# A change to a kernel

A Trainium2 kernel in raw Bass. Each change is traced through the code before it is run; then its result is given, and at the end why.

## The inputs

From the reference program:

~~~python
kernel_name = 'mk_gnn_preln_d4_gnn_r64_5a35c5'
~~~

The reference program's inputs, by name, type and shape:

~~~text
x: float32 [10000, 512]
src: int32 [5000]
dst: int32 [5000]
edge_attr_128: float32 [5000, 128]
edge_type_8: int32 [5000]
edge_weight: float32 [5000]
L0_gnn_W1: float32 [640, 1280]
L0_gnn_b1: float32 [1280]
L0_gnn_W2: float32 [1280, 1280]
L0_gnn_b2: float32 [1280]
L0_gnn_W3: float32 [1792, 640]
L0_gnn_b3: float32 [640]
L0_gnn_W4: float32 [640, 512]
L0_gnn_b4: float32 [512]
L1_gnn_W: float32 [512, 512]
L1_gnn_a_src: float32 [8, 64]
L1_gnn_a_dst: float32 [8, 64]
L1_gnn_et_emb: float32 [8, 8]
L1_gnn_ln_gamma: float32 [512]
L1_gnn_ln_beta: float32 [512]
L2_gnn_W: float32 [512, 512]
L2_gnn_b: float32 [512]
L3_gnn_W_gcn: float32 [512, 128]
L3_gnn_b_gcn: float32 [128]
L3_gnn_W_fc: float32 [512, 128]
L3_gnn_b_fc: float32 [512]
~~~

## The kernel

This version passes the check below. Parts that the changes do not touch are left out, as marked.

~~~python
import concourse.bass as bass
from concourse import mybir
from contextlib import ExitStack
F32 = mybir.dt.float32
F32R = mybir.dt.float32r
I32 = mybir.dt.int32
U32 = mybir.dt.uint32
U16 = mybir.dt.uint16
ALU = mybir.AluOpType
ACT = mybir.ActivationFunctionType
P = 128
NODES = 10000
EDGES = 5000
F = 512
FE = 128
IN = F + FE
HID = 2 * IN
KF = F // P
KI = IN // P
KH = HID // P
HEADS = 8
HD = F // HEADS
GW = F // 2
HALF = IN // 2
GROUP = 4
NEW = P - 1
ET = 40
EG = ET // GROUP
ER = EG // 2
NT = 80
NG = NT // GROUP
NR = NG // 2
ROWS_E = ET * P
ROWS_N = NT * P
ROWS_T = ROWS_E + ET
EPS = 1e-5
XW = F + 4
FAR = 1.0e6
assert ET * NEW >= EDGES and NT * P >= NODES and (ET - 1) * NEW < EDGES
def group_rows(table, g, cols):
    return table[bass.ds(g * (GROUP * P), GROUP * P), 0:cols].rearrange("(j p) f -> p j f", p=P)
def tiles(x, width=F):
    return [x[:, i // GROUP, i % GROUP, 0:width] for i in range(2 * GROUP)]
def over(ap, shape):
    return ap.broadcast_to(shape)
def layer_norm_stats(dve, rows, st, steps, base, var_ready):
    for i, row in enumerate(rows):
        dve.bn_stats(st["raw"][:, i, :], row).then_inc(steps, 1)
    dve.wait_ge(steps, base + len(rows))
    dve.sem_inc(st["go"], 1)
    for i in range(len(rows)):
        dve.bn_aggr(st["mv"][:, i, :], st["raw"][:, i, :]).then_inc(var_ready, 1)
def layer_norm_std(act, st, eps):
    return act.activation(st["std"][:, :], st["mv"][:, :, 1], ACT.Sqrt, bias=eps[:, 0:1])
def layer_norm_scale(dve, st, steps, base, norm_ready, times=None):
    dve.reciprocal(st["rstd"][:, :], st["std"][:, :]).then_inc(steps, 1)
    dve.wait_ge(steps, base)
    if times is not None:
        dve.tensor_tensor(st["rstd"][:, :], st["rstd"][:, :], times, ALU.mult).then_inc(steps, 1)
        dve.wait_ge(steps, base + 1)
    dve.scalar_tensor_tensor(out=st["shift"][:, :], in0=st["mv"][:, :, 0], scalar=-1.0, in1=st["rstd"][:, :],
# ... lines 62 to 74 left out
    def sem(self, name):
        self.sems.append(self.nc.alloc_semaphore(name))
        return self.sems[-1]
# ... lines 78 to 87 left out
def split_on_act(act, raw, hi, loaded, count, hi_done):
    act.wait_ge(loaded, count)
# ... lines 90 to 93 left out
def three(pe, out, a, b, first, last):
# ... lines 95 to 97 left out
    return pe.matmul(out, al, bh, start=False, stop=last)
def prepare(nc, core, a, keep, l0):
    sem = core.sem
# ... lines 101 to 111 left out
    with ExitStack() as st:
# ... lines 113 to 117 left out
        last = sb("last", [P, ET])
# ... lines 119 to 146 left out
        def blocks(engine, body):
            with engine.Fori(0, KH // 2 - 1) as it:
# ... lines 149 to 152 left out
        with nc.Block() as block:
# ... lines 154 to 224 left out
            def _(dve):
# ... lines 226 to 241 left out
                step(dve.tensor_tensor(last[:, :], dst_i[:, :], nxt_i[:, :], ALU.not_equal))
                step(dve.tensor_tensor(val[:, :], last[:, :], slot_i[:, :], ALU.mult))
# ... lines 244 to 247 left out
                step(dve.tensor_tensor(val2[:, :], last[:, :], move[:, :], ALU.mult))
# ... lines 249 to 293 left out
                with dve.Fori(0, KH // 2 - 1) as it:
# ... lines 295 to 361 left out
def layer0_edges(nc, core, a, keep, l0, T0):
    sem = core.sem
    idx_staged, go = sem("b_idx"), sem("b_go")
    x_loaded = [sem("b_x0"), sem("b_x1")]
    attr_loaded = [sem("b_attr0"), sem("b_attr1")]
    dve_init = sem("b_init")
    ln_step, var_ready, std_ready, norm_ready, h_ready = (sem("b_" + n) for n in ("lnstep", "var", "std", "norm", "h"))
# ... lines 369 to 376 left out
    with ExitStack() as st:
# ... lines 378 to 397 left out
        with nc.Block() as block:
            @block.gpsimd
            def _(pool):
                with pool.Fori(0, ER + 1) as r:
# ... lines 402 to 405 left out
                    for i in range(2 * GROUP):
                        pool.indirect_dma_start(X[:, i // GROUP, i % GROUP, :], None, a["x"][:, :],
                                                bass.IndirectOffsetOnAxis(idx[:, i:i + 1], 0),
                                                bounds_check=NODES - 1, oob_is_err=False).then_inc(x_loaded[i // GROUP], 16)
                    pool.wait_ge(x_loaded[0], r * 64 + 64)
                    pool.wait_ge(x_loaded[1], r * 64 + 64)
                    pool.sem_inc(go, 1)
            @block.sync
            def _(sp):
                for b in range(2):
                    sp.dma_start(attr[:, b, :, :], a["attr_win"][:, b, :, :]).then_inc(attr_loaded[b], 16)
                with sp.Fori(0, ER) as r:
# ... lines 418 to 425 left out
                for b in range(2):
                    sp.wait_ge(attr_loaded[b], 16 * (ER + 1))
            @block.scalar
            def _(act):
# ... lines 430 to 437 left out
                def norm(r):
# ... lines 439 to 460 left out
                def edge_rows(r, t):
                    nr, nb, during, last = turn_plan(r, t)
# ... lines 463 to 474 left out
                    transposed(nr, nb, last)
                act.wait_ge(dve_init, 4)
                norm(0)
                transposed(0, 0, range(KI))
                with act.Fori(0, ER) as r:
# ... lines 480 to 495 left out
            def _(dve):
# ... lines 497 to 501 left out
                def norm(r):
                    dve.wait_ge(x_loaded[0], r * 64 + 64)
                    dve.wait_ge(x_loaded[1], r * 64 + 64)
# ... lines 505 to 530 left out
                def edge_rows(r, t):
                    nr, nb, during, last = turn_plan(r, t)
# ... lines 533 to 545 left out
                    transposed(nr, nb, last)
                norm(0)
                transposed(0, 0, range(KI))
                with dve.Fori(0, ER) as r:
# ... lines 550 to 554 left out
                    for m in range(KH):
# ... lines 556 to 559 left out
                        if m == 4:
                            norm(r + 1)
# ... lines 562 to 565 left out
            def _(pe):
# ... lines 567 to 588 left out
                def second(r, b, j):
                    t = 4 * b + j
                    nr, nb, during, last = turn_plan(r, t)
# ... lines 592 to 603 left out
                    transpose(nr, nb, last)
# ... lines 605 to 616 left out
                with pe.Fori(0, ER) as r:
# ... lines 618 to 629 left out
def layer0_nodes(nc, core, a, keep, T0, x1):
    sem = core.sem
    w3_loaded, w_loaded, w_hi, w_lo, init = sem("c_w3"), sem("c_w"), sem("c_whi"), sem("c_wlo"), sem("c_init")
    x_loaded = [sem("c_x0"), sem("c_x1")]
# ... lines 634 to 636 left out
    ln_step, var_ready, std_ready, norm_ready, h_ready = (sem("c_" + n) for n in ("lnstep", "var", "std", "norm", "h"))
# ... lines 638 to 642 left out
    GT = 2 * GROUP
    with ExitStack() as st:
# ... lines 645 to 662 left out
        with nc.Block() as block:
            @block.sync
            def _(sp):
                def load(g, b):
                    sp.dma_start(X[:, b, :, :], group_rows(a["x"], g, F)).then_inc(x_loaded[b], 16)
# ... lines 668 to 686 left out
                with sp.Fori(0, NR - 2) as r:
# ... lines 688 to 695 left out
                for r in (NR - 2, NR - 1):
                    sp.wait_ge(tp_ready, r * TPR + 2 * KF)
                    for b in range(2):
                        if r == NR - 1:
                            load(b, b)
                        elif b:
                            load_last(X, b, x_loaded)
# ... lines 703 to 712 left out
                for b in range(2):
                    sp.wait_ge(stored[b], 16 * NR)
                    sp.wait_ge(x_loaded[b], 16 * (NR + 1) + 32 * b)
            @block.gpsimd
            def _(pool):
# ... lines 718 to 721 left out
                def round_(r, late):
                    pool.tensor_copy(idx[:, :], keep["slot"][:, bass.ds(r * GT, GT)]).then_inc(idx_staged, 1)
                    pool.wait_ge(idx_staged, r + 1)
                    pool.wait_ge(u_out, r * (2 * GT) + 4)
                    pool.sem_inc(go, 1)
                    for i in range(GT):
                        pool.indirect_dma_start(G[:, i // GROUP, i % GROUP, :], None, T0[:, :],
                                                bass.IndirectOffsetOnAxis(idx[:, i:i + 1], 0),
                                                bounds_check=ROWS_E - 1, oob_is_err=False).then_inc(run_loaded[i // GROUP], 16)
                    for b in range(2):
                        pool.wait_ge(res_loaded[b], r * 16 + (16 + late * b))
                        pool.tensor_tensor(XB[:, b, :, :], XB[:, b, :, :], over(b4[:, :].unsqueeze(1), [P, GROUP, F]),
                                           ALU.add).then_inc(res_ready, 1)
                    for b in range(2):
                        pool.wait_ge(run_loaded[b], r * 64 + 64)
                    pool.sem_inc(go, 1)
                with pool.Fori(0, NR - 1) as r:
                    round_(r, 0)
                round_(NR - 1, 32)
            @block.scalar
            def _(act):
# ... lines 743 to 767 left out
                with act.Fori(0, NR) as r:
# ... lines 769 to 778 left out
            def _(dve):
                def stats(r, late, first):
                    if first % GROUP == 0:
                        b = first // GROUP
                        dve.wait_ge(x_loaded[b], r * 16 + (16 + late * b))
# ... lines 784 to 820 left out
                def round_(r, late):
                    for j in range(GROUP):
                        add_run(r, 0, j)
                    for j in range(GROUP):
                        add_run(r, 1, j)
                        hidden(r, 0, Z_SLOT[j])
                        stats(r + 1, late, 2 * j)
                    for j in range(GROUP):
                        if j == 0:
                            scale(r + 1)
                        add_residual(r, 0, j)
                        hidden(r, 1, Z_SLOT[j])
                    for j in range(GROUP):
                        add_residual(r, 1, j)
                        turned_rows(r + 1, (2 * j, 2 * j + 1))
# ... lines 836 to 841 left out
                with dve.Fori(0, NR - 2) as r:
                    round_(r, 0)
                for r in (NR - 2, NR - 1):
                    round_(r, 32)
            @block.tensor
            def _(pe):
# ... lines 848 to 889 left out
                with pe.Fori(0, NR) as r:
# ... lines 891 to 901 left out
def layer1_messages(nc, core, a, keep, x1, msg, logit):
    sem = core.sem
# ... lines 904 to 906 left out
    x_loaded = [sem("d_x0"), sem("d_x1")]
    ln_step, var_ready, std_ready, norm_ready, h_ready = (sem("d_" + n) for n in ("lnstep", "var", "std", "norm", "h"))
# ... lines 909 to 913 left out
    with ExitStack() as st:
# ... lines 915 to 931 left out
        with nc.Block() as block:
# ... lines 933 to 943 left out
            def _(pool):
                pool.memset(diag[:, :, :, :], 0.0).then_inc(diag_set, 1)
                def gather(g, b, before, turned):
                    pool.wait_ge(x_loaded[b], before)
# ... lines 948 to 954 left out
                    for i in range(2 * GROUP):
                        pool.indirect_dma_start(X[:, b, i // GROUP, i % GROUP, :], None, x1[:, :],
                                                bass.IndirectOffsetOnAxis(idx[:, b, i:i + 1], 0),
                                                bounds_check=ROWS_N - 1, oob_is_err=False).then_inc(x_loaded[b], 16)
# ... lines 959 to 961 left out
                with pool.Fori(0, ER) as r:
                    gather(r * 2 + 1, 1, r * 128, r * 16)
                    gather(r * 2 + 2, 0, r * 128 + 128, r * 16 + 8)
                pool.wait_ge(x_loaded[0], 128 * (ER + 1))
                pool.wait_ge(x_loaded[1], 128 * ER)
                pool.sem_inc(go, 1)
            @block.scalar
            def _(act):
# ... lines 970 to 998 left out
                with act.Fori(0, ER) as r:
# ... lines 1000 to 1021 left out
            def _(dve):
                def stats(b, q, loaded):
                    if q == 0:
                        dve.wait_ge(x_loaded[b], loaded)
# ... lines 1026 to 1067 left out
                with dve.Fori(0, ER) as r:
# ... lines 1069 to 1084 left out
            def _(pe):
# ... lines 1086 to 1117 left out
                with pe.Fori(0, ER) as r:
# ... lines 1119 to 1143 left out
def layer1_softmax(nc, core, a, keep, logit, match):
    sem = core.sem
    loaded, same_ready, turned, flat, fwd_done, bwd_done, shifted, exped, back, out_done = (
        sem("s_" + n) for n in ("loaded", "same", "turned", "flat", "fwd", "bwd", "shift", "exp", "back", "out"))
    built = sem("s_built")
    with ExitStack() as st:
# ... lines 1150 to 1157 left out
        with nc.Block() as block:
            @block.sync
            def _(sp):
                sp.dma_start(ids[:, :], a["dst_flat"].broadcast_to([HEADS, ROWS_E])).then_inc(loaded, 16)
# ... lines 1162 to 1181 left out
            def _(dve):
# ... lines 1183 to 1188 left out
                dve.wait_ge(loaded, 16)
# ... lines 1190 to 1199 left out
def layer1_sums(nc, core, a, keep, msg, prob, match, T1):
    sem = core.sem
# ... lines 1202 to 1206 left out
    with ExitStack() as st:
# ... lines 1208 to 1217 left out
        with nc.Block() as block:
            @block.sync
            def _(sp):
                with sp.Fori(0, EG) as g:
# ... lines 1222 to 1229 left out
            def _(act):
                with act.Fori(0, EG) as g:
# ... lines 1232 to 1237 left out
            def _(pool):
                pool.wait_ge(init, 1)
                with pool.Fori(0, EG) as g:
# ... lines 1241 to 1250 left out
            def _(dve):
# ... lines 1252 to 1271 left out
                def group(g, last):
                    for j in range(GROUP):
                        if j < GROUP - 2:
                            split(g, j + 2)
                        elif not last:
# ... lines 1277 to 1280 left out
                with dve.Fori(0, EG - 1) as g:
# ... lines 1282 to 1314 left out
def layer1_nodes(nc, core, a, keep, x1, T1, x2):
    sem = core.sem
    w_loaded, init, idx_staged, go = sem("n_w"), sem("n_init"), sem("n_idx"), sem("n_go")
    x_loaded = [sem("n_x0"), sem("n_x1")]
    run_loaded = [sem("n_g0"), sem("n_g1")]
    ln_step, var_ready, std_ready, norm_ready, h_ready = (sem("n_" + n) for n in ("lnstep", "var", "std", "norm", "h"))
    ln2_step, var2_ready, std2_ready, norm2_ready, n_ready = (sem("n2_" + n) for n in ("lnstep", "var", "std", "norm", "n"))
    res_ready, added, times_gamma, out_ready = sem("n_res"), sem("n_added"), sem("n_gamma"), sem("n_out")
    stored = sem("n_stored")
    GT = 2 * GROUP
    with ExitStack() as st:
# ... lines 1326 to 1333 left out
        def rounds(engine, body):
            with engine.Fori(0, NR // 2 - 1) as q:
                for rb in range(2):
                    body(q, rb, True, True)
            body(NR // 2 - 1, 0, True, False)
            body(NR // 2 - 1, 1, False, False)
        def following(q, rb):
            return (q, 1) if rb == 0 else (q + 1, 0)
        with nc.Block() as block:
            @block.sync
            def _(sp):
                sp.dma_start(gamma[:, :], a["L1_gnn_ln_gamma"].rearrange("(o n) -> o n", o=1).broadcast_to([P, F])).then_inc(w_loaded, 16)
                sp.dma_start(beta[:, :], a["L1_gnn_ln_beta"].rearrange("(o n) -> o n", o=1).broadcast_to([P, F])).then_inc(w_loaded, 16)
                def load(q, rb):
                    for b in range(2):
                        sp.dma_start(X[:, rb, b, :, :], group_rows(x1, q * 4 + (2 * rb + b), F)).then_inc(x_loaded[rb], 16)
                def body(q, rb, one_more, two_more):
                    for b in range(2):
                        sp.wait_ge(out_ready, q * 16 + (8 * rb + 4 * b + 4))
                        sp.dma_start(group_rows(x2, q * 4 + (2 * rb + b), XW), O[:, b, :, :]).then_inc(stored, 16)
                    if two_more:
                        load(q + 1, rb)
# ... lines 1356 to 1360 left out
            def _(pool):
# ... lines 1362 to 1364 left out
                def gather(q, rb):
                    r = q * 2 + rb
# ... lines 1367 to 1369 left out
                    for i in range(GT):
                        pool.indirect_dma_start(G[:, rb, i // GROUP, i % GROUP, :], None, T1[:, :],
                                                bass.IndirectOffsetOnAxis(idx[:, i:i + 1], 0),
                                                bounds_check=ROWS_T - 1, oob_is_err=False).then_inc(run_loaded[rb], 16)
                    pool.wait_ge(run_loaded[rb], q * 128 + 128)
                    pool.sem_inc(go, 1)
                def body(q, rb, one_more, two_more):
                    r = q * 2 + rb
                    pool.wait_ge(h_ready, r * GT + GT)
                    pool.sem_inc(go, 1)
                    for b in range(2):
                        pool.tensor_tensor(X[:, rb, b, :, :], X[:, rb, b, :, :], over(beta[:, :].unsqueeze(1), [P, GROUP, F]),
                                           ALU.add).then_inc(res_ready, 1)
                    if one_more:
                        pool.wait_ge(out_ready, r * GT)
                        pool.sem_inc(go, 1)
                        gather(*following(q, rb))
# ... lines 1387 to 1389 left out
            def _(act):
                def norm1(q, rb):
                    r = q * 2 + rb
# ... lines 1393 to 1396 left out
                    for i in range(GT):
                        relu_norm(act, H[:, i // GROUP, i % GROUP, :], X[:, rb, i // GROUP, i % GROUP, :], one, i).then_inc(h_ready, 1)
                def body(q, rb, one_more, two_more):
                    r = q * 2 + rb
# ... lines 1401 to 1403 left out
                    for i in range(GT):
                        g = G[:, rb, i // GROUP, i % GROUP, :]
                        act.activation(g, g, ACT.Identity, bias=two["shift"][:, i:i + 1],
                                       scale=two["rstd"][:, i:i + 1]).then_inc(n_ready, 1)
                    if one_more:
                        norm1(*following(q, rb))
# ... lines 1410 to 1412 left out
            def _(dve):
                dve.wait_ge(w_loaded, 32)
                def stats1(q, rb, rows):
                    if 0 in rows:
                        dve.wait_ge(x_loaded[rb], q * 32 + 32)
                    for i in rows:
                        dve.bn_stats(one["raw"][:, i, :], X[:, rb, i // GROUP, i % GROUP, :]).then_inc(ln_step, 1)
                def mean1(q, rb):
                    r = q * 2 + rb
# ... lines 1422 to 1425 left out
                def scale1(q, rb):
                    r = q * 2 + rb
                    dve.wait_ge(std_ready, r + 1)
                    layer_norm_scale(dve, one, ln_step, r * 9 + 9, norm_ready)
                def body(q, rb, one_more, two_more):
                    r = q * 2 + rb
                    sums = [G[:, rb, i // GROUP, i % GROUP, :] for i in range(GT)]
                    dve.wait_ge(run_loaded[rb], q * 128 + 128)
# ... lines 1434 to 1442 left out
                    if one_more:
                        nxt = following(q, rb)
# ... lines 1445 to 1452 left out
                    layer_norm_scale(dve, two, ln2_step, r * 9 + 9, norm2_ready)
                    if one_more:
                        stats1(*nxt, (3, 4, 5, 6, 7))
                        mean1(*nxt)
                    dve.wait_ge(stored, r * 32)
                    dve.tensor_copy(O[:, :, :, F:XW].rearrange("p b j c -> p (b j) c"),
                                    over(keep["dis"][:, bass.ds(r * GT, GT)].unsqueeze(2), [P, GT, XW - F])).then_inc(times_gamma, 1)
                    for i in range(GT + 1):
                        if i < GT:
                            dve.wait_ge(n_ready, r * GT + (i + 1))
                            dve.tensor_tensor(sums[i], sums[i], gamma[:, :], ALU.mult).then_inc(times_gamma, 1)
                        if i == GT - 1 and one_more:
                            scale1(*nxt)
                        if i:
                            if (i - 1) % GROUP == 0:
                                dve.wait_ge(res_ready, r * 2 + ((i - 1) // GROUP + 1))
                            dve.wait_ge(times_gamma, r * 9 + (i + 1))
                            dve.tensor_tensor(O[:, (i - 1) // GROUP, (i - 1) % GROUP, 0:F], sums[i - 1],
                                              X[:, rb, (i - 1) // GROUP, (i - 1) % GROUP, :], ALU.add).then_inc(out_ready, 1)
                stats1(0, 0, range(GT))
                mean1(0, 0)
                scale1(0, 0)
                rounds(dve, body)
# ... lines 1476 to 1482 stand in the diff
    stored = [sem(f"f_st{b}") for b in range(GROUP)]
    RS = 2
    GT = 2 * GROUP
    W = XW
    HW = W // 2
    with ExitStack() as st:
        sb = lambda n, s, d=F32: core.sb(st, "f_" + n, s, d)
        X = sb("X", [P, ET, XW])
        stt = core.stats(st, "f")
        zeros = sb("zeros", [P, HW])
        heads = sb("heads", [P, ET, ET], F32R)
        Yh, Yl = sb("Yh", [P, GROUP, W], F32R), sb("Yl", [P, GROUP, W], F32R)
        T = sb("T", [P, GROUP, W])
        s = core.ps(st, "f_s_ps", [P, 2 * RS, 512])
        c = core.ps(st, "f_c_ps", [P, 2, 512])
        def tile(r, i, width=F):
            return X[:, bass.ds(r * GT + i, 1), 0:width].rearrange("p o f -> p (o f)")
        with nc.Block() as block:
            @block.sync
            def _(sp):
                with sp.Fori(0, EG) as g:
                    for j in range(GROUP):
                        for h in range(2):
                            sp.wait_ge(t_out[h], g * GROUP + (j + 1 + RS))
                        sp.dma_start(T2[bass.ds((g * GROUP + j) * P, P), :], T[:, j, 0:F + 2]).then_inc(stored[j], 16)
                for h in range(2):
                    sp.wait_ge(t_out[h], ET + 1 + RS)
                sp.dma_start(T2[ROWS_E:ROWS_T, :], T[0:ET, 0, 0:F + 2]).then_inc(stored[0], 16)
                for j in range(GROUP):
                    sp.wait_ge(stored[j], 16 * EG + (16 if j == 0 else 0))
# ... lines 1513 to 1524 stand in the diff
                    relu_norm(act, tile(r, i), tile(r, i), stt, i).then_inc(h_ready, 1)
                def root(r):
                    act.wait_ge(var_ready, r * GT + GT)
                    layer_norm_std(act, stt, keep["eps"]).then_inc(std_ready, 1)
                    act.wait_ge(norm_ready, r + 1)
                def split(r, i):
                    act.wait_ge(h_ready, r * GT + (i + 1))
                    act.wait_ge(masked, r + (i // GT + 1))
                    act.wait_ge(row_ready, r * GT + (i + 1))
                    act.copy(Yh[:, i % GROUP, :], tile(r, i, W)).then_inc(y_hi, 1)
                def out(r, i):
                    j = i % GROUP
                    act.wait_ge(sum_ready, r * GT + (i + 1))
                    act.wait_ge(stored[j], r * 32 + 16 * (i // GROUP))
                    act.copy(T[:, j, HW:W], s[:, 2 * (i % RS) + 1, 0:HW]).then_inc(t_out[1], 1)
                def round_(r, last):
                    for i in range(GT):
                        if not (last and i >= GT - 2):
                            split(r, i + 2)
                        out(r, i)
                        if i >= GROUP and not last:
                            if i == GROUP:
                                root(r + 1)
                            norm_row(r + 1, 2 * i - GT)
                            norm_row(r + 1, 2 * i - GT + 1)
# ... lines 1550 to 1554 left out
                with act.Fori(0, ER - 1) as r:
                    round_(r, False)
                round_(ER - 1, True)
                act.wait_ge(row_ready, ET + GROUP + 1)
                act.wait_ge(stored[0], 16 * EG)
                act.copy(T[0:ET, 0, HW:W], c[0:ET, 1, 0:HW]).then_inc(t_out[1], 1)
            @block.vector
            def _(dve):
                dve.memset(zeros[:, :], 0.0).then_inc(init, 1)
                head_matrix(dve, keep, heads).then_inc(init, 1)
                def stats(r, i):
                    dve.bn_stats(stt["raw"][:, i, :], tile(r, i)).then_inc(ln_step, 1)
                def scale(r):
                    ends = X[:, bass.ds(r * GT, GT), F:XW]
                    own = X[0:1, bass.ds(r * GT, GT), F:XW]
                    dve.tensor_scalar(own, own, 0.0, None, ALU.mult).then_inc(masked, 1)
                    dve.wait_ge(ln_step, r * 10 + GT)
                    dve.sem_inc(stt["go"], 1)
                    for i in range(GT):
                        dve.bn_aggr(stt["mv"][:, i, :], stt["raw"][:, i, :]).then_inc(var_ready, 1)
                    dve.wait_ge(masked, r + 1)
                    dve.wait_ge(std_ready, r + 1)
                    layer_norm_scale(dve, stt, ln_step, r * 10 + 9, norm_ready, ends[:, :, 0])
                def split(r, i):
# ... lines 1579 to 1591 stand in the diff
                            split(r, i + 2)
                        dve.wait_ge(sum_ready, r * GT + (i + 1))
                        dve.wait_ge(stored[j], r * 32 + 16 * (i // GROUP))
# ... lines 1595 to 1610 stand in the diff
            @block.tensor
            def _(pe):
                pe.sem_inc(t_out[0], RS)
                pe.sem_inc(t_out[1], RS)
                pe.sem_inc(row_ready, GROUP)
                pe.wait_ge(init, 2)
                for h in range(2):
                    pe.matmul(c[0:ET, h, 0:HW], zeros[:, 0:ET], zeros[:, :], start=True, stop=False)
                for r in range(ER):
                    for i in range(GT):
                        j, b = i % GROUP, i % RS
                        t = r * GT + i
                        pe.wait_ge(y_lo, t + 1)
                        for h in range(2):
                            pe.wait_ge(t_out[h], t + 1)
                        own = match[:, t, :]
                        head = heads[:, t, :]
                        for h in range(2):
                            w = slice(HW * h, HW * h + HW)
                            pe.matmul(s[:, 2 * b + h, 0:HW], own, Yh[:, j, w], start=True, stop=False)
                            mm = pe.matmul(s[:, 2 * b + h, 0:HW], own, Yl[:, j, w], start=False, stop=True)
                        mm.then_inc(sum_ready, 1)
                        for h in range(2):
# ... lines 1634 to 1640 left out
def layer2_nodes(nc, core, a, keep, x2, T2, x3):
    sem = core.sem
    w_loaded, w_hi, w_lo, init = sem("g_w"), sem("g_whi"), sem("g_wlo"), sem("g_init")
    idx_staged, go = sem("g_idx"), sem("g_go")
    RING = 4
    x_loaded = [sem(f"g_x{u}") for u in range(RING)]
    run_loaded, stored = ([sem(f"g_{n}{b}") for b in range(2)] for n in ("run", "st"))
    ln_step, var_ready, std_ready, norm_ready, h_ready = (sem("g_" + n) for n in ("lnstep", "var", "std", "norm", "h"))
# ... lines 1649 to 1652 left out
    with ExitStack() as st:
# ... lines 1654 to 1668 left out
        def groups(engine, body):
            with engine.Fori(0, NG // RING - 1) as it:
# ... lines 1671 to 1678 left out
        with nc.Block() as block:
            @block.sync
            def _(sp):
                def load(it, u):
                    sp.dma_start(X[:, u, :, :], group_rows(x2, it * RING + u, XW)).then_inc(x_loaded[u], 16)
# ... lines 1684 to 1699 left out
            def _(pool):
                pool.memset(G[:, :, :, :], 0.0).then_inc(init, 1)
                pool.wait_ge(init, 1)
                def gather(it, u):
# ... lines 1704 to 1711 left out
                    for j in range(GROUP):
                        pool.indirect_dma_start(G[:, b, j, :], None, T2[:, :],
                                                bass.IndirectOffsetOnAxis(idx[:, b, j:j + 1], 0),
                                                bounds_check=ROWS_T - 1, oob_is_err=False).then_inc(run_loaded[b], 16)
# ... lines 1716 to 1728 left out
            def _(act):
# ... lines 1730 to 1747 left out
                def body(it, u):
                    nxt = (it, u + 1) if u < 3 else (it + 1, 0)
                    two = (it, u + 2) if u < 2 else (it + 1, u - 2)
                    turn, norm = there(it, u, 1), there(it, u, 2)
                    if turn:
                        turned(*nxt, 0)
                    if norm:
# ... lines 1755 to 1758 left out
                    if norm:
                        norm_rows(*two, (0, 1))
                    relu(it, u, 1)
                    if norm:
# ... lines 1763 to 1766 left out
                    if norm:
# ... lines 1768 to 1778 left out
            def _(dve):
                def stats(it, u):
                    dve.wait_ge(x_loaded[u], it * 16 + 16)
# ... lines 1782 to 1822 left out
                def body(it, u):
                    nxt = (it, u + 1) if u < 3 else (it + 1, 0)
                    two = (it, u + 2) if u < 2 else (it + 1, u - 2)
                    turn, norm = there(it, u, 1), there(it, u, 2)
                    if norm:
# ... lines 1828 to 1831 left out
                    if norm:
# ... lines 1833 to 1836 left out
                    if norm:
# ... lines 1838 to 1843 left out
                    if norm:
# ... lines 1845 to 1864 left out
                def product(it, u, j):
                    pe.wait_ge(biased, it * 16 + (4 * u + j + 1))
                    for c in range(KF):
                        if j == 0:
                            pe.wait_ge(tp_free, it * 16 + (4 * u + c + 1 + 2))
                        mm = three(pe, o[:, j, :], (hTh[:, u % 2, c, j * P:(j + 1) * P], hTl[:, u % 2, c, j * P:(j + 1) * P]),
                                   (Wh[:, c, :], Wl[:, c, :]), c == 0, c == KF - 1)
                    mm.then_inc(o_ready, 1)
                def body(it, u):
                    nxt = (it, u + 1) if u < 3 else (it + 1, 0)
                    for j in range(GROUP):
                        product(it, u, j)
                        if there(it, u, 1):
                            for c in ((0,), (1,), (2, 3), ())[j]:
                                turn(*nxt, c)
                pe.sem_inc(tp_free, 2)
                pe.sem_inc(biased, GROUP)
                pe.sem_inc(out_ready, GROUP)
                for c in range(KF):
                    turn(0, 0, c)
                pe.wait_ge(w_lo, 1)
                groups(pe, body)
def layer3_edges(nc, core, a, keep, x3, match, T3):
# ... lines 1888 to 1894 stand in the diff
    y_read = sem("h_yread")
    sum_ready, rows_done, row_hi, row_lo = (sem("h_" + n) for n in ("sum", "rows", "rowhi", "rowlo"))
    sum_hi, sum_lo, z_ready, z_out = sem("h_sumhi"), sem("h_sumlo"), sem("h_z"), sem("h_zout")
    stored = [sem(f"h_st{b}") for b in range(GROUP)]
    D = FE
    GP = GROUP * P
    with ExitStack() as st:
        sb = lambda n, s, d=F32: core.sb(st, "h_" + n, s, d)
        X = sb("X", [P, ET, F])
        H = sb("H", [P, 2, GROUP, F])
        stt = core.stats(st, "h")
        hTh, hTl = sb("hTh", [P, KF, GP], F32R), sb("hTl", [P, KF, GP], F32R)
        Wraw, Wh, Wl = sb("Wraw", [P, KF, D]), sb("Wh", [P, KF, D], F32R), sb("Wl", [P, KF, D], F32R)
        Wf, Wfh, Wfl = sb("Wf", [P, F]), sb("Wfh", [P, F], F32R), sb("Wfl", [P, F], F32R)
        bg, bgw = sb("bg", [P, 1]), sb("bgw", [P, P])
        bf, const = sb("bf", [P, F]), sb("const", [P, F])
        M = sb("M", [P, GP])
        Y = sb("Y", [P, GROUP, D])
        zeros = sb("zeros", [P, P])
        heads = sb("heads", [P, ET, ET], F32R)
        Ch, Cl = sb("Ch", [P, ET], F32R), sb("Cl", [P, ET], F32R)
        Sh, Sl = sb("Sh", [P, GP], F32R), sb("Sl", [P, GP], F32R)
        Z = sb("Z", [P, GROUP, F])
# ... lines 1918 to 1923 left out
        def both(b):
            return slice(GROUP * b, GROUP * b + GROUP)
        def rounds(engine, body):
            with engine.Fori(0, ER - 1) as r:
                for b in range(2):
                    body(r * 2 + b, b, True, True)
            body(EG - 2, 0, True, False)
            body(EG - 1, 1, False, False)
        with nc.Block() as block:
            @block.sync
            def _(sp):
                sp.dma_start(Wraw[:, :, :], a["L3_gnn_W_gcn"].rearrange("(k p) n -> p k n", p=P)).then_inc(w_loaded, 16)
                sp.dma_start(Wf[:, :], a["WfT"]).then_inc(w_loaded, 16)
                sp.dma_start(bg[:, :], a["L3_gnn_b_gcn"].rearrange("(p o) -> p o", o=1)).then_inc(w_loaded, 16)
                sp.dma_start(bf[:, :], a["L3_gnn_b_fc"].rearrange("(o n) -> o n", o=1).broadcast_to([P, F])).then_inc(w_loaded, 16)
                with sp.Fori(0, EG) as g:
                    for j in range(GROUP):
                        sp.wait_ge(z_out, g * GROUP + (j + 1 + 2))
                        sp.dma_start(T3[bass.ds((g * GROUP + j) * P, P), :], Z[:, j, :]).then_inc(stored[j], 16)
                sp.wait_ge(z_out, ET + 1 + 2)
                sp.dma_start(T3[ROWS_E:ROWS_T, :], Z[0:ET, 0, :]).then_inc(stored[0], 16)
                for j in range(GROUP):
                    sp.wait_ge(stored[j], 16 * EG + (16 if j == 0 else 0))
# ... lines 1947 to 1958 stand in the diff
                    act.wait_ge(var_ready, g * 4 + 4)
                    act.activation(stt["std"][:, both(b)], stt["mv"][:, both(b), 1], ACT.Sqrt, bias=keep["eps"][:, 0:1]).then_inc(std_ready, 1)
                def norm_rows(g, b, rows):
                    act.wait_ge(norm_ready, g + 1)
                    for j in rows:
                        relu_norm(act, H[:, b, j, :], X[:, bass.ds(g * GROUP + j, 1), :].rearrange("p o f -> p (o f)"),
                                  stt, GROUP * b + j).then_inc(h_ready, 1)
                def turned(g, c):
                    act.wait_ge(m_ready, g)
                    act.wait_ge(tp_ready, g * 4 + (c + 1))
                    act.copy(hTh[:, c, :], tp[:, c % 2, :]).then_inc(hT_hi, 1)
                def messages(g):
                    act.wait_ge(m_ready, g + 1)
                    act.wait_ge(y_ready, g)
                    act.copy(M[:, :], m[:, :]).then_inc(m_out, 1)
                def body(g, b, turn, norm):
                    if turn:
                        for c in range(KF):
                            turned(g + 1, c)
                    act.wait_ge(sum_ready, g + 1)
                    act.wait_ge(z_ready, g * GROUP)
                    act.copy(Sh[:, :], sT[:, :]).then_inc(sum_hi, 1)
                    if norm:
# ... lines 1982 to 1985 left out
                    if norm:
# ... lines 1987 to 1999 left out
            def _(dve):
# ... lines 2001 to 2003 left out
                def mean(g, b):
                    dve.wait_ge(ln_step, g * 5 + 4)
                    dve.sem_inc(stt["go"], 1)
                    for i in range(GROUP * b, GROUP * b + GROUP):
                        dve.bn_aggr(stt["mv"][:, i, :], stt["raw"][:, i, :]).then_inc(var_ready, 1)
                def scale(g, b):
                    n = both(b)
                    dve.wait_ge(std_ready, g + 1)
                    dve.reciprocal(stt["rstd"][:, n], stt["std"][:, n]).then_inc(ln_step, 1)
                    dve.wait_ge(ln_step, g * 5 + 5)
                    dve.scalar_tensor_tensor(out=stt["shift"][:, n], in0=stt["mv"][:, n, 0], scalar=-1.0, in1=stt["rstd"][:, n],
                                             op0=ALU.mult, op1=ALU.mult).then_inc(norm_ready, 1)
                def turned(g, c):
                    dve.wait_ge(hT_hi, g * 4 + (c + 1))
                    dve.tensor_tensor(hTl[:, c, :], tp[:, c % 2, :], hTh[:, c, :].bitcast(F32), ALU.subtract).then_inc(tp_free, 1)
                def weigh(g):
                    dve.wait_ge(y_ready, g + 1)
                    dve.wait_ge(y_read, g)
                    dve.tensor_tensor(Y[:, :, :], y[:, :].rearrange("p (j d) -> p j d", d=D),
                                      over(keep["wgt"][:, bass.ds(g * GROUP, GROUP)].unsqueeze(2), [P, GROUP, D]),
                                      ALU.mult).then_inc(y_out, 1)
                def out(g, j):
                    dve.wait_ge(z_ready, g * GROUP + (j + 1))
# ... lines 2027 to 2036 stand in the diff
                    if norm:
                        mean(g + 2, b)
                    dve.wait_ge(sum_hi, g + 1)
                    dve.tensor_tensor(Sl[:, :], sT[:, :], Sh[:, :].bitcast(F32), ALU.subtract).then_inc(sum_lo, 1)
                    if norm:
                        scale(g + 2, b)
                    out(g, 0)
                    out(g, 1)
                    if turn:
                        weigh(g + 1)
                    out(g, 2)
                    out(g, 3)
# ... lines 2049 to 2056 stand in the diff
                split_on_dve(dve, Wraw[:, :, :], Wh[:, :, :], Wl[:, :, :], w_hi, 1, w_lo)
                split_on_dve(dve, Wf[:, :], Wfh[:, :], Wfl[:, :], w_hi, 2, w_lo)
                dve.tensor_copy(bgw[:, :], over(bg[:, 0:1], [P, P])).then_inc(w_lo, 1)
                for c in range(KF):
                    turned(0, c)
                dve.wait_ge(const_ready, 1)
                dve.tensor_tensor(const[:, :], z[:, 0, :], bf[:, :], ALU.add).then_inc(const_out, 1)
                weigh(0)
                dve.wait_ge(const_out, 1)
                rounds(dve, body)
                dve.wait_ge(row_hi, 1)
                dve.tensor_tensor(Cl[:, :], cT[:, 0:ET], Ch[:, :].bitcast(F32), ALU.subtract).then_inc(row_lo, 1)
                dve.wait_ge(z_ready, ET + 1)
                dve.wait_ge(stored[0], 16 * EG)
                dve.tensor_tensor(Z[0:ET, 0, :], z[0:ET, 0, :], const[0:ET, :], ALU.add).then_inc(z_out, 1)
            @block.tensor
            def _(pe):
                def turn(g, b, c):
                    pe.wait_ge(h_ready, g * 4 + 4)
                    pe.wait_ge(tp_free, g * 4 + (c + 1))
                    for j in range(GROUP):
                        mm = pe.transpose(tp[:, c % 2, j * P:(j + 1) * P], H[:, b, j, c * P:(c + 1) * P], keep["ident"][:, :])
                    mm.then_inc(tp_ready, 1)
                def product(g):
# ... lines 2081 to 2095 left out
                def body(g, b, following, norm):
# ... lines 2097 to 2135 left out
def layer3_nodes(nc, core, a, keep, x3, T3, out):
    sem = core.sem
    w_loaded, wide, const_ready, const_out = sem("i_w"), sem("i_wide"), sem("i_const"), sem("i_constout")
    idx_staged, go, filled = sem("i_idx"), sem("i_go"), sem("i_fill")
    x_loaded, run_loaded, stored = ([sem(f"i_{n}{b}") for b in range(2)] for n in ("x", "g", "st"))
    out_ready = sem("i_out")
    with ExitStack() as st:
# ... lines 2143 to 2149 left out
        with nc.Block() as block:
            @block.sync
            def _(sp):
# ... lines 2153 to 2155 left out
                with sp.Fori(0, NR) as r:
                    for b in range(2):
                        sp.wait_ge(stored[b], r * 16)
                        sp.dma_start(X[:, b, :, :], group_rows(x3, r * 2 + b, F)).then_inc(x_loaded[b], 16)
            @block.gpsimd
            def _(pool):
                with pool.Fori(0, NR) as r:
                    for b in range(2):
# ... lines 2164 to 2170 left out
                        for i in range(GROUP):
                            pool.indirect_dma_start(G[:, b, i, :], None, T3[:, :], bass.IndirectOffsetOnAxis(idx[:, b, i:i + 1], 0),
                                                    bounds_check=ROWS_T - 1, oob_is_err=False).then_inc(run_loaded[b], 16)
            @block.scalar
            def _(act):
# ... lines 2176 to 2180 left out
                with act.Fori(0, NR - 1) as r:
# ... lines 2182 to 2195 left out
            def _(dve):
# ... lines 2197 to 2200 left out
                with dve.Fori(0, NR) as r:
                    for b in range(2):
                        dve.wait_ge(x_loaded[b], r * 16 + 16)
# ... lines 2204 to 2209 left out
def program(nc, a, out, stop_after=9):
    core = Core(nc)
    with core.whole:
# ... lines 2213 to 2222 left out
        def table(name, rows, width, last):
            return out if last == stop_after else nc.dram_tensor(name, (rows, width), F32).ap()
        T0 = table("T0", ROWS_E, IN, 1)
        x1 = table("x1", ROWS_N, F, 2)
        T1 = table("T1", ROWS_T, F, 3)
        x2 = table("x2", ROWS_N, XW, 4)
        T2 = table("T2", ROWS_T, F + 2, 5)
        x3 = table("x3", ROWS_N, F, 6)
# ... lines 2231 to 2263 left out
def lay_out(inputs, np):
# ... lines 2265 to 2278 left out
    after = np.concatenate([nxt[1:, :ET], nxt[1:2, 1:]])
    after[0] = dw[0]
# ... lines 2281 to 2283 left out
    count = windows(src, np, ET, ROWS_N, ROWS_N)
    count[0] = ROWS_N
# ... lines 2286 to 2308 left out
~~~

## The check

Each version is built for the chip and then run in the instruction-level simulator with its race detector on. The run must end, and the outputs must be finite and agree with the reference within bounds. A version can fail by a data race, a semaphore race, a deadlock, NaN or inf, wrong values, a read of memory that it has not written, or a refusal by the build. The simulator fills memory that was never written with NaN and refuses most reads of bytes that still belong to an earlier tile.

## Change 1, to the kernel above

~~~diff
--- before.py
+++ after.py
@@ -1476,7 +1476,7 @@
 def layer2_edges(nc, core, a, keep, x2, match, T2):
     sem = core.sem
     go = sem("f_go")
-    x_loaded = [sem("f_x0"), sem("f_x1")]
+    x_loaded = [sem(f"f_x{j}") for j in range(GROUP)]
     ln_step, var_ready, std_ready, norm_ready, h_ready = (sem("f_" + n) for n in ("lnstep", "var", "std", "norm", "h"))
     init, masked, y_hi, y_lo, sum_ready, row_ready = (sem("f_" + n) for n in ("init", "masked", "yhi", "ylo", "sum", "row"))
     t_out = [sem("f_o0"), sem("f_o1")]
@@ -1513,12 +1513,11 @@
             @block.gpsimd
             def _(pool):
                 for t in range(ET):
-                    r, i = t // GT, t % GT
-                    if i == 0 and r >= 2:
-                        pool.wait_ge(x_loaded[r % 2], 128 * (r // 2))
+                    if t >= GROUP:
+                        pool.wait_ge(x_loaded[t % GROUP], 16 * (t // GROUP))
                         pool.sem_inc(go, 1)
                     pool.indirect_dma_start(X[:, t, :], None, x2[:, :], bass.IndirectOffsetOnAxis(keep["src"][:, t:t + 1], 0),
-                                            bounds_check=ROWS_N - 1, oob_is_err=False).then_inc(x_loaded[r % 2], 16)
+                                            bounds_check=ROWS_N - 1, oob_is_err=False).then_inc(x_loaded[t % GROUP], 16)
             @block.scalar
             def _(act):
                 def norm_row(r, i):
@@ -1579,13 +1578,15 @@
                     dve.wait_ge(y_hi, r * GT + (i + 1))
                     dve.tensor_tensor(Yl[:, i % GROUP, :], tile(r, i, W), Yh[:, i % GROUP, :].bitcast(F32),
                                       ALU.subtract).then_inc(y_lo, 1)
-                def round_(r, last, loaded):
+                def landed(r, b):
+                    for j in range(GROUP):
+                        dve.wait_ge(x_loaded[j], r * 32 + 16 * (b + 1))
+                def round_(r, last):
                     for i in range(GT):
                         j = i % GROUP
                         if i < GROUP and not last:
-                            if i == 0:
-                                for b in range(2):
-                                    dve.wait_ge(x_loaded[b], loaded[b])
+                            if i % 2 == 0:
+                                landed(r + 1, i // 2)
                             stats(r + 1, 2 * i)
                             stats(r + 1, 2 * i + 1)
                         if not (last and i >= GT - 2):
@@ -1595,16 +1596,16 @@
                         dve.tensor_copy(T[:, j, 0:HW], s[:, 2 * (i % RS), 0:HW]).then_inc(t_out[0], 1)
                         if i == GROUP - 1 and not last:
                             scale(r + 1)
-                dve.wait_ge(x_loaded[0], 128)
                 for i in range(GT):
+                    if i % GROUP == 0:
+                        landed(0, i // GROUP)
                     stats(0, i)
                 scale(0)
                 split(0, 0)
                 split(0, 1)
-                with dve.Fori(0, 2) as q:
-                    round_(q * 2, False, (q * 128 + 128, q * 128 + 128))
-                    round_(q * 2 + 1, False, (q * 128 + 256, q * 128 + 128))
-                round_(ER - 1, True, None)
+                with dve.Fori(0, ER - 1) as r:
+                    round_(r, False)
+                round_(ER - 1, True)
                 dve.wait_ge(row_ready, ET + GROUP + 1)
                 dve.wait_ge(stored[0], 16 * EG)
                 dve.tensor_copy(T[0:ET, 0, 0:HW], c[0:ET, 0, 0:HW]).then_inc(t_out[0], 1)
@@ -1888,7 +1889,7 @@
     sem = core.sem
     w_loaded, w_hi, w_lo, const_ready, const_out, init = (sem("h_" + n) for n in ("w", "whi", "wlo", "const", "constout", "init"))
     go = sem("h_go")
-    x_loaded = [sem("h_x0"), sem("h_x1")]
+    x_loaded = [sem(f"h_x{j}") for j in range(GROUP)]
     ln_step, var_ready, std_ready, norm_ready, h_ready = (sem("h_" + n) for n in ("lnstep", "var", "std", "norm", "h"))
     tp_ready, tp_free, hT_hi = sem("h_tp"), sem("h_tpfree"), sem("h_hThi")
     m_ready, m_out, y_ready, y_out = sem("h_m"), sem("h_mout"), sem("h_y"), sem("h_yout")
@@ -1947,12 +1948,11 @@
             @block.gpsimd
             def _(pool):
                 for t in range(ET):
-                    g, j = t // GROUP, t % GROUP
-                    if j == 0 and g >= 2:
-                        pool.wait_ge(x_loaded[g % 2], 64 * (g // 2))
+                    if t >= GROUP:
+                        pool.wait_ge(x_loaded[t % GROUP], 16 * (t // GROUP))
                         pool.sem_inc(go, 1)
                     pool.indirect_dma_start(X[:, t, :], None, x3[:, :], bass.IndirectOffsetOnAxis(keep["src"][:, t:t + 1], 0),
-                                            bounds_check=ROWS_N - 1, oob_is_err=False).then_inc(x_loaded[g % 2], 16)
+                                            bounds_check=ROWS_N - 1, oob_is_err=False).then_inc(x_loaded[t % GROUP], 16)
             @block.scalar
             def _(act):
                 def root(g, b):
@@ -2027,10 +2027,9 @@
                     dve.wait_ge(stored[j], g * 16)
                     dve.tensor_tensor(Z[:, j, :], z[:, j % 2, :], const[:, :], ALU.add).then_inc(z_out, 1)
                 def body(g, b, turn, norm):
-                    if norm:
-                        dve.wait_ge(x_loaded[b], g * 32 + (128 - 32 * b))
                     for j in range(GROUP):
                         if norm:
+                            dve.wait_ge(x_loaded[j], g * 16 + 48)
                             stats(g + 2, b, j)
                         if turn:
                             turned(g + 1, j)
@@ -2049,8 +2048,8 @@
                 dve.memset(zeros[:, :], 0.0).then_inc(init, 1)
                 head_matrix(dve, keep, heads).then_inc(init, 1)
                 for g in range(2):
-                    dve.wait_ge(x_loaded[g], 64)
-                    for j in range(GROUP):
+                    for j in range(GROUP):
+                        dve.wait_ge(x_loaded[j], 16 * (g + 1))
                         stats(g, g, j)
                     mean(g, g)
                     scale(g, g)
~~~

### Trace

1. The diff, hunk by hunk.
   - Layer 2 semaphores: `x_loaded` goes from two names to four, `f_x0` to `f_x3`.
   - Layer 2 pool: gather `t` into `X[:, t, :]` posts 16 on `x_loaded[t % GROUP]`. The pool waits `16 * (t // GROUP)` there from `t = 4`, then increments `go`.
   - Layer 2 `round_`: `landed(r, b)` waits on all four semaphores. It is called at `i` 0 and 2, replacing the `loaded` pair.
   - Layer 2 start and loop: `landed(0, i // GROUP)` replaces `wait_ge(x_loaded[0], 128)`, and `Fori(0, ER - 1)` replaces the two-round loop body.
   - Layer 3 semaphores: four, `h_x0` to `h_x3`.
   - Layer 3 pool: the same scheme.
   - Layer 3 DVE `body`: one wait per row, `g * 16 + 48`.
   - Layer 3 DVE start: one wait per row, `16 * (g + 1)`.

2. Layer 2 pool. Can two gathers be in flight on one semaphore, so that a partial sum meets a wait? Gathers `t` = 0 to 3 go out on semaphores 0 to 3 with no wait. At `t = 4` the pool waits for `x_loaded[0]` >= 16, and only gather 0 can have raised it. At `t = 20` it waits for `x_loaded[0]` >= 80, which is the full count of gathers 0, 4, 8, 12 and 16. At `t = 39` it waits for `x_loaded[3]` >= 144, from nine gathers. The Trainium skill, on why a DMA increments its semaphore by 16, warns that two DMAs in flight on one semaphore can fill each other's count, and asks for the full 16. Here the next DMA on a semaphore is issued only after the previous one has given all its 16, so any multiple of 16 names one gather.

3. Does the pool's wait really stand before the DMA issue? The order is `pool.wait_ge(...)`, `pool.sem_inc(go, 1)`, `pool.indirect_dma_start(...)`, the same triple as before, only more frequent. It runs 36 times per layer. No printed line waits on `go` in either of these layers, so its larger final value meets nothing. Semaphore values top out at 160.

4. Layer 2 tile to count. Tile `t = 8r + i` uses semaphore `i % 4` and is gather number `2r + i // 4` there, so it needs `16 * (2r + i // 4 + 1)`. `landed(r, b)` waits for `r * 32 + 16 * (b + 1)` on all four, which equals that with `b = i // 4`. Before the loop, `i = 0` calls `landed(0, 0)`, value 16, for rows 0 to 3. `i = 4` calls `landed(0, 1)`, value 32, for rows 4 to 7. Rows and counts agree.

5. Inside `round_`, are rows read before their wait? At `i = 0`, `landed(r + 1, 0)` precedes rows 0 and 1, and at `i = 1` rows 2 and 3 are read. At `i = 2`, `landed(r + 1, 1)` precedes rows 4 and 5, and at `i = 3` rows 6 and 7 are read. For `r = 0` the values are 48 and 64, which are tiles 8 to 11 and 12 to 15. For `r = 2` they are 112 and 128, tiles 24 to 31. For `r = 3` they are 144 and 160, tiles 32 to 39. Each row is covered.

6. Other users of `X` lost the old all-at-once wait. Could `scale(r + 1)` or the scalar engine touch a row that is still arriving? `scale` writes `X[0:1, ..., F:XW]` at `i == GROUP - 1`, after both `landed` calls of that round on the same queue. The scalar engine normalises after `norm_ready`, which comes from the end of `scale`. Its `split` waits `h_ready` and `masked`. DVE's `split(r, i)` waits `y_hi`. For `i + 2 = 8`, tile `8r + 8` belongs to the next round, whose `scale` ran at `i = 3`. The chain from DMA to every reader holds.

7. Loop bounds. `ET = 40`, `EG = 10`, `ER = 5`. The old `Fori(0, 2)` ran rounds 0 to 3 and then `round_(ER - 1, True, None)`, so the upper bound is exclusive. `Fori(0, ER - 1)` gives `r` = 0 to 3, followed by round 4, matching the scalar engine's `act.Fori(0, ER - 1)`. The `stored[j]` thresholds `r * 32 + 16 * (i // GROUP)`, `sum_ready` at `r * 8 + i + 1` and `y_hi` use `r` linearly, with the same numbers as `q * 2` and `q * 2 + 1` gave. Buffer indices in the round (`i % GROUP`, `i % RS`) do not depend on the round's parity, so folding two rounds into one body changes no slot. The `loaded` argument is gone from both calls and from the definition, so no stale parameter remains.

8. Layer 3 start. For `g = 0`, row `j` waits for `x_loaded[j]` >= 16, which is gather `t = j`. For `g = 1` it waits for 32, gather `4 + j`. The statistics themselves, `stats(g, g, j)`, have their body in left-out lines, but the same arguments are passed.

9. Layer 3 `body`. `stats(g + 2, b, j)` reads tile `4(g + 2) + j`, gather number `g + 2` on semaphore `j`, needing `16 * (g + 3)` = `g * 16 + 48`. Trip `g = 0` gives 48, `g = 4` gives 112 and `g = 7` gives 160. `rounds` sets `norm` for `g` = 0 to 7 only, so the last tile group is 9 and the highest wait is exactly the total. `mean(g + 2, b)` follows all four rows, and the scalar engine's `norm_rows` waits `norm_ready`, so no other reader outruns the gathers.

10. Can the new waits deadlock? The pool waits only on its own earlier DMAs in both layers, whose targets are distinct `X` rows that need no freeing. DVE waiting for row `j` between calls of `turned(g + 1, j)` delays other engines but never the pool.

11. Block end. Could a gather still be posting when semaphores are cleared or reused? The pool's own code in the section does not wait for its last four. DVE does: `landed(4, 1)` at 160 on all four in layer 2, and 160 on each `j` in layer 3. All 40 gathers are therefore observed in each layer.

12. Semaphore supply. Each layer takes two more of the 256 that the Trainium skill gives per core. `core.sem` keeps a list, but its release is in left-out lines, so the total cannot be formed. The new names do not collide with the printed ones in their layers.

13. Weighing. Thresholds, rows, loop trips and final drains all agree, and reducing each semaphore to one outstanding DMA tightens the counting. The riskiest new access is `bn_stats` of rows 4 and 5 in `round_`, closed by `landed(r + 1, i // 2)` at `i = 2`; the next is layer 3's per-row read, closed by `g * 16 + 48`. Only the unseen semaphore total leaves doubt. The forecast is a pass.

Verdict before the run: it passes the check (chance of passing: 90 in 100).

### Result

The version passed the check. It also gave the right result on a Trainium2 chip.

## Why change 1 passed

A near version failed with a semaphore race:

~~~text
SemaphoreRace: Pool (I-7933) waits for semaphore $101 f_x0 >= 16, which can be met by Pool (I-7925) (incremented it to 16) and also by Pool (I-7931) (incremented it to 48): on hardware the wait may pass after either.
~~~

From that version to this one:

~~~diff
--- before.py
+++ after.py
@@ -34,5 +34,4 @@
 ROWS_N = NT * P
 ROWS_T = ROWS_E + ET
-AHEAD = 3
 EPS = 1e-5
 XW = F + 4
@@ -1478,5 +1477,5 @@
     sem = core.sem
     go = sem("f_go")
-    x_loaded = [sem("f_x0"), sem("f_x1")]
+    x_loaded = [sem(f"f_x{j}") for j in range(GROUP)]
     ln_step, var_ready, std_ready, norm_ready, h_ready = (sem("f_" + n) for n in ("lnstep", "var", "std", "norm", "h"))
     init, masked, y_hi, y_lo, sum_ready, row_ready = (sem("f_" + n) for n in ("init", "masked", "yhi", "ylo", "sum", "row"))
@@ -1515,11 +1514,9 @@
             def _(pool):
                 for t in range(ET):
-                    r = t // GT
-                    if t >= AHEAD:
-                        rb, ib = (t - AHEAD) // GT, (t - AHEAD) % GT
-                        pool.wait_ge(x_loaded[rb % 2], 128 * (rb // 2) + 16 * ib + 16)
+                    if t >= GROUP:
+                        pool.wait_ge(x_loaded[t % GROUP], 16 * (t // GROUP))
                         pool.sem_inc(go, 1)
                     pool.indirect_dma_start(X[:, t, :], None, x2[:, :], bass.IndirectOffsetOnAxis(keep["src"][:, t:t + 1], 0),
-                                            bounds_check=ROWS_N - 1, oob_is_err=False).then_inc(x_loaded[r % 2], 16)
+                                            bounds_check=ROWS_N - 1, oob_is_err=False).then_inc(x_loaded[t % GROUP], 16)
             @block.scalar
             def _(act):
@@ -1582,11 +1579,13 @@
                     dve.tensor_tensor(Yl[:, i % GROUP, :], tile(r, i, W), Yh[:, i % GROUP, :].bitcast(F32),
                                       ALU.subtract).then_inc(y_lo, 1)
-                def round_(r, last, loaded):
+                def landed(r, b):
+                    for j in range(GROUP):
+                        dve.wait_ge(x_loaded[j], r * 32 + 16 * (b + 1))
+                def round_(r, last):
                     for i in range(GT):
                         j = i % GROUP
                         if i < GROUP and not last:
-                            if i == 0:
-                                for b in range(2):
-                                    dve.wait_ge(x_loaded[b], loaded[b])
+                            if i % 2 == 0:
+                                landed(r + 1, i // 2)
                             stats(r + 1, 2 * i)
                             stats(r + 1, 2 * i + 1)
@@ -1598,14 +1597,14 @@
                         if i == GROUP - 1 and not last:
                             scale(r + 1)
-                dve.wait_ge(x_loaded[0], 128)
                 for i in range(GT):
+                    if i % GROUP == 0:
+                        landed(0, i // GROUP)
                     stats(0, i)
                 scale(0)
                 split(0, 0)
                 split(0, 1)
-                with dve.Fori(0, 2) as q:
-                    round_(q * 2, False, (q * 128 + 128, q * 128 + 128))
-                    round_(q * 2 + 1, False, (q * 128 + 256, q * 128 + 128))
-                round_(ER - 1, True, None)
+                with dve.Fori(0, ER - 1) as r:
+                    round_(r, False)
+                round_(ER - 1, True)
                 dve.wait_ge(row_ready, ET + GROUP + 1)
                 dve.wait_ge(stored[0], 16 * EG)
@@ -1891,5 +1890,5 @@
     w_loaded, w_hi, w_lo, const_ready, const_out, init = (sem("h_" + n) for n in ("w", "whi", "wlo", "const", "constout", "init"))
     go = sem("h_go")
-    x_loaded = [sem("h_x0"), sem("h_x1")]
+    x_loaded = [sem(f"h_x{j}") for j in range(GROUP)]
     ln_step, var_ready, std_ready, norm_ready, h_ready = (sem("h_" + n) for n in ("lnstep", "var", "std", "norm", "h"))
     tp_ready, tp_free, hT_hi = sem("h_tp"), sem("h_tpfree"), sem("h_hThi")
@@ -1950,11 +1949,9 @@
             def _(pool):
                 for t in range(ET):
-                    g = t // GROUP
-                    if t >= AHEAD:
-                        gb, jb = (t - AHEAD) // GROUP, (t - AHEAD) % GROUP
-                        pool.wait_ge(x_loaded[gb % 2], 64 * (gb // 2) + 16 * jb + 16)
+                    if t >= GROUP:
+                        pool.wait_ge(x_loaded[t % GROUP], 16 * (t // GROUP))
                         pool.sem_inc(go, 1)
                     pool.indirect_dma_start(X[:, t, :], None, x3[:, :], bass.IndirectOffsetOnAxis(keep["src"][:, t:t + 1], 0),
-                                            bounds_check=ROWS_N - 1, oob_is_err=False).then_inc(x_loaded[g % 2], 16)
+                                            bounds_check=ROWS_N - 1, oob_is_err=False).then_inc(x_loaded[t % GROUP], 16)
             @block.scalar
             def _(act):
@@ -2031,8 +2028,7 @@
                     dve.tensor_tensor(Z[:, j, :], z[:, j % 2, :], const[:, :], ALU.add).then_inc(z_out, 1)
                 def body(g, b, turn, norm):
-                    if norm:
-                        dve.wait_ge(x_loaded[b], g * 32 + (128 - 32 * b))
                     for j in range(GROUP):
                         if norm:
+                            dve.wait_ge(x_loaded[j], g * 16 + 48)
                             stats(g + 2, b, j)
                         if turn:
@@ -2053,6 +2049,6 @@
                 head_matrix(dve, keep, heads).then_inc(init, 1)
                 for g in range(2):
-                    dve.wait_ge(x_loaded[g], 64)
-                    for j in range(GROUP):
+                    for j in range(GROUP):
+                        dve.wait_ge(x_loaded[j], 16 * (g + 1))
                         stats(g, g, j)
                     mean(g, g)
~~~

The easiest place to break was the finer counting. A wait for a partial count is sound only if one particular gather must have finished for the count to be reached.

The near version waited with `AHEAD = 3`. At `t = 3` the wait was `x_loaded[0]` >= 16, but gathers 0, 1 and 2 had all been issued on that semaphore with no wait between them. The message says the wait for `f_x0` >= 16 can be met by the increment to 16 or the one to 48. At 16 per gather, the 16 is the first gather's increment and the 48 the third's, which are gathers 0 and 2 in the code. The Trainium skill on DMA semaphores gives the ground: increments arrive from engines that finish independently, and two DMAs in flight on one semaphore can fill each other's count.

Here gather `t` posts on `x_loaded[t % GROUP]`, and `pool.wait_ge(x_loaded[t % GROUP], 16 * (t // GROUP))` stands before it, so a semaphore has one gather in flight. Any multiple of 16 then names one gather. `landed` asks for `r * 32 + 16 * (b + 1)` on all four, and layer 3 asks for `g * 16 + 48`. Those are the numbers of the tiles read next: in round 3, which calls `landed(4, b)`, 144 and 160; for `g = 7`, 160.

The trace in hindsight. The forecast was right. Step 2 decided it: it asked whether two gathers could share a semaphore in flight and closed that with the full-count wait at `t = 4`, 20 and 39. Steps 4, 5, 8 and 9 tied the vector engine's thresholds to tiles. Step 3's top value of 160 holds for the `x_loaded` semaphores alone: `stored[0]` ends at 176. Step 8 rested on the left-out body of `stats`, and step 3's word on `go` covers printed lines only. The doubt in step 12, whether the semaphores suffice, is settled for this program by the build and the check. The chip run gave the right result; that is one observation and does not prove every schedule.

To carry over. When a change makes DMA waits finer, check for each semaphore how many DMAs can be in flight on it when a wait reads a partial total. One in flight, issued only after the full count of the one before, makes each multiple of 16 name a single transfer.
